# A change to a kernel

A Trainium2 kernel in Tile for eight cores. Each change is traced through the code before it is run; then its result is given, and at the end why.

## The inputs

From the reference program:

~~~python
kernel_name = 'mk_prb_d1_jaxref_r8_47fc06'
~~~

The reference program's inputs, by name, type and shape, before any split over the cores:

~~~text
L0_attn_hidden_states: bfloat16 [1, 1024, 256]
L0_attn_Wq_down: bfloat16 [64, 256]
L0_attn_bq_down: bfloat16 [64]
L0_attn_Wkv_down: bfloat16 [64, 256]
L0_attn_bkv_down: bfloat16 [64]
L0_attn_Wq_up: bfloat16 [128, 64]
L0_attn_bq_up: bfloat16 [128]
L0_attn_Wk_up: bfloat16 [128, 64]
L0_attn_bk_up: bfloat16 [128]
L0_attn_Wv_up: bfloat16 [256, 64]
L0_attn_bv_up: bfloat16 [256]
L0_attn_Wo: bfloat16 [256, 256]
L0_attn_bo: bfloat16 [256]
L0_ffn_router_w: bfloat16 [8, 256]
L0_ffn_gate_up_proj: bfloat16 [8, 256, 1024]
L0_ffn_down_proj: bfloat16 [8, 512, 256]
L0_ffn_shared_gate_w: bfloat16 [256, 512]
L0_ffn_shared_up_w: bfloat16 [256, 512]
L0_ffn_shared_down_w: bfloat16 [512, 256]
~~~

## The kernel

This version passes the check below.

~~~python
import numpy as np
import ml_dtypes
from contextlib import ExitStack
import concourse.bass as bass
import concourse.tile as tile
from concourse import mybir
BF = mybir.dt.bfloat16
F32 = mybir.dt.float32
ALU = mybir.AluOpType
ACT = mybir.ActivationFunctionType
AX = mybir.AxisListType
ENG = mybir.EngineType
bf16 = ml_dtypes.bfloat16
P = 128
NT = 8
H = 256
CAP = 64
SHIFT = 50.0
def input_shard_spec():
    return {}
def _consts():
    ident = np.eye(P, dtype=np.float32)
    tri = np.triu(np.ones((P, P), np.float32), 1)
    iota = np.broadcast_to(np.arange(256, dtype=np.float32), (P, 256))
    cpc = np.concatenate([tri, iota], 1).astype(bf16)
    inv = 1.0 / 10000.0 ** (np.arange(0, 64, 2, dtype=np.float64) / 64)
    inv = np.concatenate([inv, inv])
    tok = (np.arange(P)[None, :] * NT + np.arange(NT)[:, None]).astype(np.float64)
    ang = tok[None] * inv[:, None, None]
    c, s = np.cos(ang), np.sin(ang)
    rk = np.zeros((P, 2, NT, P), np.float32)
    for h in range(4):
        r = slice(32 * h, 32 * h + 16)
        r2 = slice(32 * h + 16, 32 * h + 32)
        d = slice(16 * h, 16 * h + 16)
        rk[r, 0], rk[r2, 0] = c[d], s[d]
        rk[r, 1], rk[r2, 1] = s[d], c[d]
    ct, sn = c.transpose(2, 1, 0), s.transpose(2, 1, 0)
    rq = np.stack([ct, sn, sn, ct], 2)
    return ident.astype(bf16), cpc, rk.astype(bf16), np.ascontiguousarray(rq).astype(bf16)
def kernel(tc, ins, outs):
    nc = tc.nc
    x_d = ins["L0_attn_hidden_states"]
    out = outs[0]
    id_np, cpc_np, rk_np, rq_np = _consts()
    id_d = nc.inline_tensor(id_np, name="identc")
    cpc_d = nc.inline_tensor(cpc_np, name="cpc")
    rk_d = nc.inline_tensor(rk_np, name="ropek")
    rq_d = nc.inline_tensor(rq_np, name="ropeq")
    eio_d = nc.inline_tensor(np.tile(np.arange(8, dtype=np.float32), (P, 2)), name="eiota")
    hof_d = nc.inline_tensor(np.array([[0.0], [256.0]], np.float32), name="halfoff")
    with ExitStack() as st:
        sb = st.enter_context(tc.sbuf_pool(name="sb", bufs=1))
        wk = st.enter_context(tc.sbuf_pool(name="wk", bufs=2))
        th_pool = st.enter_context(tc.sbuf_pool(name="thp", bufs=4))
        pt_pool = st.enter_context(tc.sbuf_pool(name="ptp", bufs=16))
        sc_ps = st.enter_context(tc.psum_pool(name="scps", bufs=2))
        ms_ps = st.enter_context(tc.psum_pool(name="msps", bufs=3))
        av_ps = st.enter_context(tc.psum_pool(name="avps", bufs=1))
        def T(shape, dt, name):
            return sb.tile(shape, dt, name=name)
        def ms(shape, dt, name):
            return ms_ps.tile(shape, dt, tag="ms", name=name)
        def flat(t):
            return t[:].rearrange("p a b -> p (a b)")
        V, A, G, PE = nc.vector, nc.scalar, nc.gpsimd, nc.tensor
        xap = x_d[0].rearrange("(p t) h -> p t h", t=NT)
        main = tc.block(schedule_with_timeline_sim=True)
        main.__enter__()
        x_sb = T([P, NT, H], BF, "x_sb")
        identt = T([P, P], BF, "ident_sb")
        ident = identt[:]
        cpc = T([P, 384], BF, "cpc_sb")
        tri, iota = cpc[:, 0:128], cpc[:, 128:384]
        ones = T([P, P], BF, "ones")
        warm = T([P, 512], BF, "warm")
        nhalf = T([P, 6], F32, "nhalf")
        dum = T([P, 2], F32, "dum")
        floor = T([1, 512], BF, "floor")
        V.memset(warm[:], 0.0)
        V.memset(dum[:], 0.0)
        V.memset(floor[:], 0.0)
        V.memset(floor[:, 0:272].rearrange("o (h d) -> o h d", d=17)[:, :, 16:17], 1e-36)
        V.memset(nhalf[:], -0.5)
        V.memset(ones[:], 1.0)
        qz = T([P, 2, 4, 2, 16], BF, "qz")
        V.memset(qz[:], 0.0)
        wu = T([P, 4, 64], BF, "wu")
        wdn = T([64, 2, H], BF, "wdn")
        bur = T([1, 2, P], BF, "bur")
        bdn = T([64, 2], BF, "bdn")
        bup = T([P, 2], BF, "bup")
        A.dma_start(out=identt[:], in_=id_d[:, :])
        A.dma_start(out=x_sb[:, 0:2, :], in_=xap[:, 0:2, :])
        A.dma_start(out=wdn[:, 0, :], in_=ins["L0_attn_Wkv_down"][:, :])
        G.dma_start(out=wu[:, 0, :], in_=ins["L0_attn_Wk_up"][:, :])
        G.dma_start(out=wu[:, 3, :], in_=ins["L0_attn_Wq_up"][:, :])
        G.dma_start(out=bdn[:, 1:2], in_=ins["L0_attn_bq_down"][:].unsqueeze(1))
        G.dma_start(out=bur[:, 1, :], in_=ins["L0_attn_bq_up"].rearrange("(o d) -> o d", o=1))
        G.dma_start(out=wu[:, 1:3, :], in_=ins["L0_attn_Wv_up"].rearrange("(c p) l -> p c l", p=P))
        pid = nc.sync.partition_id()
        half = pid % 2
        par = (pid + 9 - half * 2) % 8
        xm = T([P, 2, H], BF, "xm")
        x_own = xm[:, 0, :]
        nc.sync.dma_start(out=xm[:, 0:1, :], in_=xap[:, bass.ds(pid, 1), :])
        nc.sync.dma_start(out=wdn[:, 1, :], in_=ins["L0_attn_Wq_down"][:, :])
        A.activation(dum[:, 1:2], dum[:, 0:1], ACT.Exp)
        vaug = T([P, NT, 16, 17], BF, "vaug")
        V.memset(vaug[:, :, :, 16:17], 1.0)
        nc.sync.dma_start(out=bdn[:, 0:1], in_=ins["L0_attn_bkv_down"][:].unsqueeze(1))
        nc.sync.dma_start(out=bur[:, 0, :], in_=ins["L0_attn_bk_up"].rearrange("(o d) -> o d", o=1))
        nc.sync.dma_start(out=x_sb[:, 2:4, :], in_=xap[:, 2:4, :])
        nc.sync.dma_start(out=x_sb[:, 4:8, :], in_=xap[:, 4:8, :])
        ropeq = T([P, 4, 64], BF, "ropeq")
        rope = T([P, 2, NT * P], BF, "rope")
        nc.sync.dma_start(out=xm[:, 1:2, :], in_=xap[:, bass.ds(par, 1), :])
        wr = T([8, H], BF, "wr")
        nc.sync.dma_start(out=wr[:], in_=ins["L0_ffn_router_w"][:, :])
        nc.sync.dma_start(out=cpc[:], in_=cpc_d[:, :])
        eiota = T([P, 2, 8], F32, "eiota_sb")
        nc.sync.dma_start(out=flat(eiota), in_=eio_d[:, :])
        hof = T([P, 1], F32, "hof")
        nc.sync.dma_start(out=hof[:], in_=hof_d[bass.ds(half, 1), :].partition_broadcast(P))
        nc.sync.dma_start(out=ropeq[:].unsqueeze(1), in_=rq_d[:, bass.ds(pid, 1), :, :])
        nc.sync.dma_start(out=rope[:], in_=rk_d.rearrange("p a t q -> p a (t q)"))
        wg = [T([P, 2, 1024], BF, f"wg{e}") for e in range(4)]
        wd = [T([P, 4, H], BF, f"wd{e}") for e in range(4)]
        wsd = T([P, 4, H], BF, "wsd")
        wo = T([P, 2, H], BF, "wo")
        bo = T([1, H], BF, "bo")
        wsg = T([P, 2, 2, 512], BF, "wsg")
        nc.sync.dma_start(out=bup[:], in_=ins["L0_attn_bv_up"].rearrange("(c p) -> p c", p=P))
        nc.sync.dma_start(out=bo[:], in_=ins["L0_attn_bo"].rearrange("(o d) -> o d", o=1))
        for e in range(4):
            nc.sync.dma_start(
                out=wg[e][:],
                in_=ins["L0_ffn_gate_up_proj"].rearrange("e (c p) f -> p (e c) f", p=P)[
                    :, bass.ds(half * 8 + e * 2, 2), :
                ],
            )
        for e in range(4):
            nc.sync.dma_start(
                out=wd[e][:],
                in_=ins["L0_ffn_down_proj"].rearrange("e (c p) h -> p (e c) h", p=P)[
                    :, bass.ds(half * 16 + e * 4, 4), :
                ],
            )
        nc.sync.dma_start(out=wo[:], in_=ins["L0_attn_Wo"].rearrange("(c p) i -> p c i", p=P))
        nc.sync.dma_start(
            out=wsg[:, :, 0, :], in_=ins["L0_ffn_shared_gate_w"].rearrange("(c p) f -> p c f", p=P)
        )
        nc.sync.dma_start(
            out=wsg[:, :, 1, :], in_=ins["L0_ffn_shared_up_w"].rearrange("(c p) f -> p c f", p=P)
        )
        nc.sync.dma_start(
            out=wsd[:], in_=ins["L0_ffn_shared_down_w"].rearrange("(c p) h -> p c h", p=P)
        )
        vpid = nc.vector.partition_id()
        vpar = (vpid + 9 - (vpid % 2) * 2) % 8
        order = ExitStack()
        acc = av_ps.tile([P, 512], F32, tag="av", name="acc")
        av1 = acc[:, 0:136].rearrange("p (h d) -> p h d", d=17)
        av2 = acc[:, 136:272].rearrange("p (h d) -> p h d", d=17)
        lgp = acc[:, 272:296].rearrange("p (a b) -> p a b", a=3)
        cum = acc[:, 296:320].rearrange("p (a b) -> p a b", a=3)
        okp = acc[0:1, 320:336]
        bvp = acc[:, 336:338]
        kc = acc[:, 338:339]
        def dummy(n, cols=512):
            for _ in range(n):
                PE.matmul(acc[:, 0:cols], lhsT=warm[:, 0:128], rhs=warm[:, 0:cols], start=True, stop=True)
        def filler(n, cols=128, gate=None):
            for _ in range(n):
                PE.matmul(
                    acc[:, 384 : 384 + cols], lhsT=warm[:, 0:128],
                    rhs=(warm if gate is None else gate)[:, 0:cols],
                    start=False, stop=False, skip_group_check=True,
                )
        def accum(dst, lhsT, rhs):
            PE.matmul(dst, lhsT=lhsT, rhs=rhs, start=False, stop=False, skip_group_check=True)
        stats = T([P, 10, 6], F32, "stats")
        mv = T([P, 10, 2], F32, "mv")
        rstd = T([P, 10], F32, "rstd")
        xn = T([P, 10, H], BF, "xn")
        def src(t):
            return x_sb[:, t, :] if t < 8 else xm[:, t - 8, :]
        def stat(t):
            V.bn_stats(stats[:, t, :], src(t))
        def rs(t0, n):
            for t in range(t0, t0 + n):
                V.bn_aggr(mv[:, t, :], stats[:, t, :])
            V.tensor_scalar(rstd[:, t0 : t0 + n], mv[:, t0 : t0 + n, 1], 1e-5, None, ALU.add)
            G.tensor_tensor(rstd[:, t0 : t0 + n], rstd[:, t0 : t0 + n], nhalf[:, 0:n], ALU.pow)
        def norm(t):
            V.tensor_scalar(
                xn[:, t, :], src(t), mv[:, t, 0:1], rstd[:, t : t + 1], ALU.subtract, ALU.mult
            )
        wT = T([64, 512], BF, "wT")
        wc = T([64, H], BF, "wc")
        wst = T([64, 2, 8], F32, "wst")
        kvE = T([P, 2, 384], BF, "kvE")
        qE = T([P, 2, P], BF, "qE")
        q1 = T([P, 2, P], BF, "q1")
        q2 = T([P, 2, P], BF, "q2")
        xT = T([P, NT, 2, P], BF, "xT")
        ktok = T([P, NT, P], BF, "ktok")
        kT = T([P, 3, NT * P], BF, "kT")
        wjunk = T([64, H], BF, "wjunk")
        def transp(p):
            xp = ms([P, 2, 2, P], BF, "xp")
            for k in range(2):
                for c in range(2):
                    PE.transpose(xp[:, k, c, :], x_sb[:, 2 * p + k, c * 128 : (c + 1) * 128], ident)
            return xp
        def rawT(b, tile_):
            for c in range(2):
                PE.transpose(tile_[:, c, :], xm[:, b, c * 128 : (c + 1) * 128], ident)
        kcol = T([P, 1], F32, "kcol")
        bkp = T([1, P], BF, "bkp")
        def kmm(t, dst, lo, hi):
            for c in range(2):
                PE.matmul(dst, lhsT=xT[:, t, c, :], rhs=kvE[:, c, lo:hi], start=c == 0, stop=c == 1)
        def kfin(p, src_ps):
            V.tensor_tensor(
                ktok[:, 2 * p : 2 * p + 2, :], src_ps,
                rstd[:, 2 * p : 2 * p + 2].unsqueeze(2).broadcast_to([P, 2, P]), ALU.mult,
            )
        def kqmm(p):
            kq = ms([P, 2, P], F32, "kq")
            for k in range(2):
                kmm(2 * p + k, kq[:, k, :], 0, 128)
            return kq[:]
        def kbackT(p):
            kp = ms([P, 256], BF, "kp")
            for k in range(2):
                PE.transpose(kp[:, k * 128 : (k + 1) * 128], ktok[:, 2 * p + k, :], ident)
            return kp
        def kTe(p, kp):
            V.tensor_scalar(kT[:, 0, p * 256 : (p + 1) * 256], kp[:], kcol[:], None, ALU.add)
        def vmm(p):
            vp = ms([P, 2, H], F32, "vp")
            for k in range(2):
                kmm(2 * p + k, vp[:, k, :], 128, 384)
            return vp
        def vev(p, vp, ks=(0, 1)):
            for k in ks:
                t = 2 * p + k
                src_ps = vp[:, k, :].rearrange("p (h d) -> p h d", d=16)
                V.tensor_scalar(vaug[:, t, :, 0:16], src_ps, rstd[:, t : t + 1], None, ALU.mult)
        order.enter_context(tc.manual_schedule(engines={ENG.PE, ENG.Activation, ENG.DVE, ENG.Pool}))
        dummy(6)
        stat(0)
        stat(1)
        stat(8)
        rs(8, 1)
        rs(0, 2)
        xp0 = transp(0)
        V.tensor_copy(xT[:, 0:2], xp0[:])
        A.activation(wjunk[:], wdn[:, 0, :], ACT.Copy, scale=-1.0 / H, accum_out=wst[:, 0, 0:1])
        A.activation(wc[:], wdn[:, 0, :], ACT.Identity, bias=wst[:, 0, 0:1])
        dummy(2, 128)
        wtp = ms([64, 256], BF, "wtp")
        PE.transpose(wtp[:, 0:128], wu[:, 0, :], ident)
        A.copy(
            wT[:, 0:128].rearrange("p (h a i) -> p a h i", h=4, a=2),
            wtp[:, 0:128].rearrange("p (a h i) -> p a h i", a=2, h=4),
        )
        dummy(4, 128)
        G.tensor_copy(
            bkp[:].rearrange("o (h a i) -> o a h i", h=4, a=2),
            bur[:, 0, :].rearrange("o (a h i) -> o a h i", a=2, h=4),
        )
        cb = sc_ps.tile([P, 2, 512], F32, tag="sc", name="cb")
        cb2 = sc_ps.tile([P, 2, 512], F32, tag="sc", name="cb2")
        for c in range(2):
            PE.matmul(
                cb[:, 0, c * 128 : (c + 1) * 128], lhsT=wc[:, c * 128 : (c + 1) * 128],
                rhs=wT[:, 0:128], start=True, stop=True,
            )
        V.tensor_copy(kvE[:, :, 0:128], cb[:, 0, 0:256].rearrange("p (c k) -> p c k", c=2))
        PE.transpose(wtp[:, 128:256], wu[:, 3, :], ident)
        A.copy(wT[:, 384:512], wtp[:, 128:256])
        PE.matmul(acc[:], lhsT=ones[0:1, :], rhs=floor[:], start=True, stop=False, skip_group_check=True)
        for c in range(2):
            PE.matmul(
                cb[:, 1, c * 128 : (c + 1) * 128], lhsT=wdn[:, 1, c * 128 : (c + 1) * 128],
                rhs=wT[:, 384:512], start=True, stop=True,
            )
        A.copy(qE[:], cb[:, 1, 0:256].rearrange("p (c k) -> p c k", c=2))
        norm(8)
        stat(2)
        stat(3)
        kfin(0, kqmm(0))
        rs(2, 2)
        stat(4)
        xop = ms([P, 2, P], BF, "xop")
        for c in range(2):
            PE.transpose(xop[:, c, :], xn[:, 8, c * 128 : (c + 1) * 128], ident)
        xoT = T([P, 2, P], BF, "xoT")
        A.copy(xoT[:], xop[:])
        wtv = ms([64, 256], BF, "wtv")
        PE.transpose(wtv[:, 0:128], wu[:, 1, :], ident)
        PE.transpose(wtv[:, 128:256], wu[:, 2, :], ident)
        accum(kc, wT[:, 0:128], bdn[:, 0:1])
        accum(kc, bkp[:], ones[0:1, 0:1])
        A.copy(kcol[:], kc)
        A.copy(wT[:, 128:384], wtv[:])
        qp = cb2[:, 0, 0:128]
        PE.matmul(
            qp, lhsT=bdn[:, 1:2].broadcast_to([64, P]), rhs=wT[:, 384:512], start=True, stop=False
        )
        PE.matmul(qp, lhsT=ones[0:1, :], rhs=bur[:, 1, :], start=False, stop=False)
        xp1 = transp(1)
        for c in range(2):
            PE.matmul(qp, lhsT=xoT[:, c, :], rhs=qE[:, c, :], start=False, stop=c == 1)
        kp = kbackT(0)
        V.tensor_copy(
            qz[:, 0, :, 0, :], qp[:, 0:64].rearrange("p (h i) -> p h i", h=4)
        )
        A.copy(qz[:, 1, :, 1, :], qp[:, 64:128].rearrange("p (h i) -> p h i", h=4))
        V.tensor_scalar(kT[:, 0, 0:256], kp[:], kcol[:], None, ALU.add)
        V.tensor_copy(xT[:, 2:4], xp1[:])
        vb = ms([P, 512], F32, "vb")
        for c in range(2):
            PE.matmul(
                vb[:, c * 256 : (c + 1) * 256], lhsT=wc[:, c * 128 : (c + 1) * 128],
                rhs=wT[:, 128:384], start=True, stop=True,
            )
        A.copy(kvE[:, :, 128:384], vb[:].rearrange("p (c k) -> p c k", c=2))
        xp2 = transp(2)
        qzp = ms([P, 2, P], BF, "qzp")
        for v in range(2):
            PE.transpose(qzp[:, v, :], qz[:, v].rearrange("p h a i -> p (h a i)"), ident)
        A.copy(q1[:], qzp[:])
        A.copy(xT[:, 4:6], xp2[:])
        sps = {}
        def smm(i):
            ph, p, hp = i // 8, (i % 8) // 2, i % 2
            sp = sc_ps.tile([P, 2, 512], F32, tag="sc", name="sp")
            n = 512 if i < 14 else 256
            PE.matmul(sp[:, 0, 0:n], lhsT=warm[:, 0:128], rhs=warm[:, 0:n], start=True, stop=True)
            for k in range(2):
                ck = 2 * p + k
                cs = slice(ck * 128, (ck + 1) * 128)
                for g in range(1 if ph == 0 else 2):
                    for j in range(2):
                        r = slice(32 * (hp * 2 + j), 32 * (hp * 2 + j) + 32)
                        if ph == 0:
                            PE.matmul(
                                sp[:, j, k * 256 : (k + 1) * 256], lhsT=kT[r, 0, cs],
                                rhs=q1[r].rearrange("p g q -> p (g q)"), start=True, stop=True,
                            )
                        else:
                            PE.matmul(
                                sp[:, j, k * 256 + g * 128 : k * 256 + (g + 1) * 128],
                                lhsT=kT[r, 1 + g, cs], rhs=q2[r, g, :], start=True, stop=True,
                            )
            sps[i] = sp
        def scores(i):
            sp = sps.pop(i)
            pt = pt_pool.tile([P, 2, 2, 2, P], BF, name="pt")
            A.activation(
                pt[:].rearrange("p a b c d -> p (a b c d)"), sp[:].rearrange("p a b -> p (a b)"),
                ACT.Exp, scale=0.25, bias=-SHIFT,
            )
            return pt
        def avmm(i, pt, av):
            ph, p, hp = i // 8, (i % 8) // 2, i % 2
            for k in range(2):
                ck = 2 * p + k
                for j in range(2):
                    for g in range(2):
                        hh = g * 4 + hp * 2 + j
                        PE.matmul(
                            av[:, hh, :], lhsT=pt[:, j, k, g, :], rhs=vaug[:, ck, ph * 8 + hh, :],
                            start=False, stop=ck == 7, skip_group_check=True,
                        )
        an = T([P, 2, P], BF, "an")
        anT = T([P, 2, P], BF, "anT")
        ok = T([P, 16], BF, "ok")
        okc = T([P, 1], F32, "okc")
        flag = T([1, 1], mybir.dt.int32, "flag")
        def check(ph, av):
            u = wk.tile([P, 8], F32, name="u")
            V.tensor_scalar(u[:], av[:, :, 16], 1e36, okc[:], ALU.is_lt, ALU.mult)
            V.scalar_tensor_tensor(
                ok[:, ph * 8 : ph * 8 + 8], av[:, :, 16], 1e-30, u[:], ALU.is_gt, ALU.mult
            )
        def avnorm(ph, av):
            rc = wk.tile([P, 8], F32, name="rc")
            V.reciprocal(rc[:], av[:, :, 16])
            V.tensor_tensor(
                an[:, ph, :].rearrange("p (h d) -> p h d", d=16), av[:, :, 0:16],
                rc[:].unsqueeze(2).broadcast_to([P, 8, 16]), ALU.mult,
            )
        def glu(h_out, g_ps, u_ps, n, shp, part=2, th=None):
            if part != 1:
                th = th_pool.tile([P, 512], BF, name="th")
            a = wk.tile([P, 512], BF, name="ga")
            def v(t):
                return t[:, 0:n].rearrange("p (a b) -> p a b", b=shp)
            if part != 1:
                A.activation(v(th), g_ps, ACT.Tanh, scale=0.5)
            if part == 0:
                return th
            V.scalar_tensor_tensor(v(a), v(th), 1.0, g_ps, ALU.add, ALU.mult)
            V.scalar_tensor_tensor(h_out, v(a), 0.5, u_ps, ALU.mult, ALU.mult)
        def krope(g, lo, hi):
            G.tensor_tensor(kT[:, 1 + g, lo:hi], kT[:, 0, lo:hi], rope[:, g, lo:hi], ALU.mult)
        rt = T([P, 2, 4, 2, 16], BF, "rt")
        ta = T([P, 2, 64], BF, "ta")
        tb = T([P, 2, 64], BF, "tb")
        def qrope():
            for d, ab in ((ta, 0), (tb, 1)):
                G.tensor_tensor(
                    d[:].rearrange("p a (h i) -> p a h i", h=4),
                    qz[:, ab, :, ab, :].unsqueeze(1).broadcast_to([P, 2, 4, 16]),
                    ropeq[:, 2 * ab : 2 * ab + 2, :].rearrange("p a (h i) -> p a h i", h=4), ALU.mult,
                )
            def hv(t, k):
                return t[:, k, :].rearrange("p (h i) -> p h i", h=4)
            G.tensor_tensor(rt[:, 0, :, 0, :], hv(ta, 0), hv(tb, 0), ALU.subtract)
            G.tensor_tensor(rt[:, 0, :, 1, :], hv(tb, 0), hv(ta, 0), ALU.subtract)
            G.tensor_tensor(
                rt[:, 1], hv(ta, 1).unsqueeze(2).broadcast_to([P, 4, 2, 16]),
                hv(tb, 1).unsqueeze(2).broadcast_to([P, 4, 2, 16]), ALU.add,
            )
        def qback():
            qrp = ms([P, 2, P], BF, "qrp")
            for g in range(2):
                PE.transpose(qrp[:, g, :], rt[:, g].rearrange("p h a i -> p (h a i)"), ident)
            return qrp
        pts = {}
        kq1 = kqmm(1)
        smm(0)
        pts[0] = scores(0)
        qrope()
        stat(5)
        kfin(1, kq1)
        stat(6)
        kp1 = kbackT(1)
        smm(1)
        pts[1] = scores(1)
        xp = transp(3)
        kTe(1, kp1)
        stat(7)
        kq2 = kqmm(2)
        rs(4, 4)
        krope(0, 0, 512)
        V.tensor_copy(xT[:, 6:8], xp[:])
        smm(2)
        pts[2] = scores(2)
        rtx = ms([P, 2, 264], BF, "rtx")
        for c in range(2):
            PE.transpose(rtx[:, c, 256:264], wr[:, c * 128 : (c + 1) * 128], ident[0:8, 0:8])
        for b in range(2):
            rawT(b, rtx[:, :, b * 128 : (b + 1) * 128])
        xrT = T([P, 2, 264], BF, "xrT")
        V.tensor_copy(xrT[:], rtx[:])
        kq3 = kqmm(3)
        smm(3)
        kfin(2, kq2)
        stat(9)
        kp2 = kbackT(2)
        pts[3] = scores(3)
        for b in range(2):
            for c in range(2):
                accum(lgp[:, b, :], xrT[:, c, b * 128 : (b + 1) * 128], xrT[:, c, 256:264])
        for c in range(2):
            accum(lgp[:, 2, :], ones[:], xrT[:, c, 256:264])
        kTe(2, kp2)
        kfin(3, kq3)
        smm(4)
        rs(9, 1)
        krope(1, 0, 512)
        lg = T([P, 3, 8], F32, "lg")
        V.tensor_copy(lg[:], lgp)
        nl = T([P, 2, 8], F32, "nl")
        for b in range(2):
            V.scalar_tensor_tensor(
                nl[:, b, :], lg[:, 2, :], mv[:, 8 + b, 0:1], lg[:, b, :], ALU.mult, ALU.subtract
            )
        kp3 = kbackT(3)
        pts[4] = scores(4)
        kTe(3, kp3)
        smm(5)
        mn = T([P, 2], F32, "mn")
        V.tensor_reduce(mn[:], nl[:], AX.X, ALU.min)
        rk = T([P, 2, 8], F32, "rk")
        V.tensor_tensor(rk[:], nl[:], mn[:].unsqueeze(2).broadcast_to([P, 2, 8]), ALU.is_gt)
        sco = T([P, 2], F32, "sco")
        V.tensor_tensor(sco[:], mn[:], rstd[:, 8:10], ALU.mult)
        V.scalar_tensor_tensor(rk[:], rk[:], 100.0, eiota[:], ALU.mult, ALU.add)
        idx = T([P, 2], F32, "idx")
        V.tensor_reduce(idx[:], rk[:], AX.X, ALU.min)
        sel = T([P, 2, 8], BF, "sel")
        V.tensor_tensor(sel[:], eiota[:], idx[:].unsqueeze(2).broadcast_to([P, 2, 8]), ALU.is_equal)
        vp = vmm(0)
        A.activation(sco[:], sco[:], ACT.Tanh, scale=-0.5)
        pts[5] = scores(5)
        for c in range(2):
            accum(bvp[:, c : c + 1], ident, bup[:, c : c + 1])
            accum(bvp[:, c : c + 1], wT[:, 128 + c * 128 : 256 + c * 128], bdn[:, 0:1])
        accum(cum[:, 0, :], tri, sel[:, 0, :])
        accum(cum[:, 1, :], tri, sel[:, 1, :])
        accum(cum[:, 1, :], ones[:], sel[:, 0, :])
        for b in range(2):
            accum(cum[:, 2, :], ones[:], sel[:, b, :])
        norm(9)
        smm(6)
        pts[6] = scores(6)
        cmx = T([P, 1], F32, "cmx")
        V.tensor_reduce(cmx[:], cum[:, 2, :], AX.X, ALU.max)
        V.tensor_scalar(okc[:], cmx[:], CAP + 0.5, None, ALU.is_lt)
        rnk = T([P, 2, 8], F32, "rnk")
        V.tensor_tensor(rnk[:], cum[:, 0:2, :], sel[:], ALU.mult)
        slot = T([P, 2], F32, "slot")
        V.tensor_reduce(slot[:], rnk[:], AX.X, ALU.add)
        V.scalar_tensor_tensor(slot[:], idx[:], float(CAP), slot[:], ALU.mult, ALU.add)
        V.tensor_scalar(slot[:], slot[:], hof[:], None, ALU.subtract)
        p0 = T([P, 2, 256], BF, "p0")
        for b in range(2):
            V.tensor_scalar(p0[:, b, :], iota, slot[:, b : b + 1], None, ALU.is_equal)
        V.tensor_scalar(sco[:], sco[:], 0.5, 0.5, ALU.mult, ALU.add)
        xs = T([P, 2, H], BF, "xs")
        for b in range(2):
            V.tensor_scalar(xs[:, b, :], xn[:, 8 + b, :], sco[:, b : b + 1], None, ALU.mult)
        bv = T([P, 2], BF, "bv")
        V.tensor_copy(bv[:], bvp)
        qrp = qback()
        krope(0, 512, 1024)
        krope(1, 512, 1024)
        smm(7)
        pts[7] = scores(7)
        V.tensor_copy(q2[:], qrp[:])
        vev(0, vp, (0,))
        smm(8)
        xep = ms([P, 2, 256], F32, "xep")
        for c in range(2):
            for b in range(2):
                PE.matmul(
                    xep[:, c, :], lhsT=xs[:, b, c * 128 : (c + 1) * 128], rhs=p0[:, b, :],
                    start=b == 0, stop=b == 1,
                )
        xe = T([P, 2, 256], BF, "xe")
        V.tensor_copy(xe[:], xep[:])
        pts[8] = scores(8)
        vev(0, vp, (1,))
        hr = T([P, 4, 256], BF, "hr")
        def gmm(e):
            gu = ms([P, 2, 4, CAP], F32, "gu")
            for k in range(2):
                for f in range(4):
                    for c in range(2):
                        f0 = k * 512 + f * 128
                        PE.matmul(
                            gu[:, k, f, :], lhsT=wg[e][:, c, f0 : f0 + 128],
                            rhs=xe[:, c, e * CAP : (e + 1) * CAP], start=c == 0, stop=c == 1,
                            skip_group_check=True,
                        )
            return gu
        def gt(gu):
            return glu(None, gu[:, 0], gu[:, 1], 4 * CAP, CAP, 0)
        def gv(e, gu, th):
            glu(hr[:, :, e * CAP : (e + 1) * CAP], gu[:, 0], gu[:, 1], 4 * CAP, CAP, 1, th)
        smm(9)
        gu0 = gmm(0)
        t0 = gt(gu0)
        pts[9] = scores(9)
        smm(10)
        gu1 = gmm(1)
        gv(0, gu0, t0)
        t1 = gt(gu1)
        gu2 = gmm(2)
        gv(1, gu1, t1)
        t2 = gt(gu2)
        pts[10] = scores(10)
        smm(11)
        gu3 = gmm(3)
        gv(2, gu2, t2)
        t3 = gt(gu3)
        avmm(0, pts[0], av1)
        avmm(1, pts[1], av1)
        pts[11] = scores(11)
        smm(12)
        pts[12] = scores(12)
        vp = vmm(1)
        gv(3, gu3, t3)
        vev(1, vp)
        p0p = ms([P, 2, 2, P], BF, "p0p")
        for sl in range(2):
            for b in range(2):
                PE.transpose(p0p[:, sl, b, :], p0[:, b, sl * 128 : (sl + 1) * 128], ident)
        p0T = T([P, 2, 2, P], BF, "p0T")
        V.tensor_copy(p0T[:], p0p[:])
        smm(13)
        woT = T([P, 2, H], BF, "woT")
        wop = ms([P, 2, H], BF, "wop")
        for c in range(2):
            for o in range(2):
                PE.transpose(wop[:, c, o * 128 : (o + 1) * 128], wo[:, o, c * 128 : (c + 1) * 128], ident)
        A.copy(woT[:], wop[:])
        pts[13] = scores(13)
        ypp = ms([P, 2, H], F32, "ypp")
        y = T([P, 2, H], BF, "y")
        for sl in range(2):
            for f in range(4):
                for e in range(2):
                    ee = 2 * sl + e
                    PE.matmul(
                        ypp[64 * e : 64 * e + 64, sl, :], lhsT=hr[:, f, ee * CAP : (ee + 1) * CAP],
                        rhs=wd[ee][:, f, :], start=f == 0, stop=f == 3, skip_group_check=True,
                        tile_position=(0, 64 * e),
                    )
        V.tensor_copy(y[:], ypp[:])
        smm(14)
        pts[14] = scores(14)
        vp = vmm(2)
        avmm(2, pts[2], av1)
        avmm(3, pts[3], av1)
        yp = ms([P, H], F32, "yp")
        for sl in range(2):
            PE.matmul(yp[:], lhsT=p0T[:, sl, 1, :], rhs=y[:, sl, :], start=sl == 0, stop=sl == 1)
        ysend = T([P, H], BF, "ysend")
        V.tensor_copy(ysend[:], yp[:])
        yall = T([P, 8, H], BF, "yall")
        groups = [list(range(8))]
        with tc.collective(replica_groups=groups, shared_outs=[yall[:]], sems=1) as cc:
            inc = cc.remote_dma_broadcast_einops(
                yall[:], ysend[:], remote_sem=cc.sems[0], repeat="R p f -> S p R f"
            )
            cc.wait_inc(cc.sems[0], inc, acquire=[yall[:]])
        vev(2, vp)
        vp = vmm(3)
        smm(15)
        sgp = ms([P, 4, P], F32, "sgp")
        sup = ms([P, 4, P], F32, "sup")
        for k, dst in ((0, sgp), (1, sup)):
            for f in range(4):
                for c in range(2):
                    PE.matmul(
                        dst[:, f, :], lhsT=wsg[:, c, k, f * 128 : (f + 1) * 128], rhs=xoT[:, c, :],
                        start=c == 0, stop=c == 1,
                    )
        hs = T([P, 4, P], BF, "hs")
        ths = glu(None, sgp[:], sup[:], 512, P, 0)
        vev(3, vp)
        pts[15] = scores(15)
        avmm(4, pts[4], av1)
        avmm(5, pts[5], av1)
        avmm(6, pts[6], av1)
        avmm(7, pts[7], av1)
        avnorm(0, av1)
        check(0, av1)
        rowp = ms([1, H], F32, "rowp")
        PE.matmul(rowp[:], lhsT=ones[0:1, 0:1], rhs=bo[:], start=True, stop=False)
        for c in range(2):
            PE.matmul(rowp[:], lhsT=bv[:, c : c + 1], rhs=woT[:, c, :], start=False, stop=c == 1)
        row = T([1, H], BF, "row")
        V.tensor_copy(row[:], rowp[:])
        glu(hs[:], sgp[:], sup[:], 512, P, 1, ths)
        avmm(8, pts[8], av2)
        avmm(9, pts[9], av2)
        avmm(10, pts[10], av2)
        avmm(11, pts[11], av2)
        avmm(12, pts[12], av2)
        avmm(13, pts[13], av2)
        avmm(14, pts[14], av2)
        atp = ms([P, P], BF, "atp")
        PE.transpose(atp[:], an[:, 0, :], ident)
        V.tensor_copy(anT[:, 0, :], atp[:])
        finp = ms([P, H], F32, "finp")
        fin = finp[:]
        PE.matmul(fin, lhsT=ones[0:1, :], rhs=row[:], start=True, stop=False, skip_group_check=True)
        for sl in range(2):
            accum(fin, p0T[:, sl, 0, :], y[:, sl, :])
        for f in range(4):
            accum(fin, hs[:, f, :], wsd[:, f, :])
        accum(fin, anT[:, 0, :], woT[:, 0, :])
        avmm(15, pts[15], av2)
        avnorm(1, av2)
        check(1, av2)
        accum(okp, ones[:, 0:1], ok[:])
        V.tensor_reduce(flag[:], okp, AX.X, ALU.min)
        atp = ms([P, P], BF, "atp")
        PE.transpose(atp[:], an[:, 1, :], ident)
        V.tensor_copy(anT[:, 1, :], atp[:])
        PE.matmul(fin, lhsT=anT[:, 1, :], rhs=woT[:, 1, :], start=False, stop=True, skip_group_check=True)
        def safe_path():
            for ph in range(2):
                for hh in range(8):
                    g, h = hh // 4, hh % 4
                    r = slice(32 * h, 32 * h + 32)
                    sp = sc_ps.tile([P, 2, 512], F32, tag="sc", name="fsp")
                    for k in range(2):
                        PE.matmul(
                            sp[:, k, :], lhsT=q1[r, g, :] if ph == 0 else q2[r, g, :],
                            rhs=kT[r, 0 if ph == 0 else 1 + g, k * 512 : (k + 1) * 512],
                            start=True, stop=True,
                        )
                    m = wk.tile([P, 1], F32, name="fm")
                    V.tensor_reduce(m[:], flat(sp), AX.X, ALU.max)
                    V.tensor_scalar(m[:], m[:], -0.25, None, ALU.mult)
                    fp = wk.tile([P, 8, P], BF, name="fp")
                    A.activation(flat(fp), flat(sp), ACT.Exp, scale=0.25, bias=m[:])
                    tp = ms([P, 8, P], BF, "ftp")
                    for t in range(NT):
                        PE.transpose(tp[:, t, :], fp[:, t, :], ident)
                    fpT = wk.tile([P, 8, P], BF, name="fpT")
                    V.tensor_copy(fpT[:], tp[:])
                    fav = ms([P, 17], F32, "fav")
                    for t in range(NT):
                        PE.matmul(
                            fav[:], lhsT=fpT[:, t, :], rhs=vaug[:, t, ph * 8 + hh, :],
                            start=t == 0, stop=t == 7,
                        )
                    rc = wk.tile([P, 1], F32, name="frc")
                    V.reciprocal(rc[:], fav[:, 16:17])
                    V.tensor_scalar(
                        an[:, ph, hh * 16 : (hh + 1) * 16], fav[:, 0:16], rc[:], None, ALU.mult
                    )
            fo = ms([P, H], F32, "fo")
            PE.matmul(fo[:], lhsT=ones[0:1, :], rhs=row[:], start=True, stop=False)
            for f in range(4):
                PE.matmul(fo[:], lhsT=hs[:, f, :], rhs=wsd[:, f, :], start=False, stop=False)
            for ph in range(2):
                fat = ms([P, P], BF, "fat")
                PE.transpose(fat[:], an[:, ph, :], ident)
                V.tensor_copy(anT[:, ph, :], fat[:])
                PE.matmul(fo[:], lhsT=anT[:, ph, :], rhs=woT[:, ph, :], start=False, stop=False)
            ss = wk.tile([P, 8], F32, name="fss")
            V.tensor_scalar(ss[:], sel[:, 0, :], sco[:, 0:1], None, ALU.mult)
            for e in range(8):
                nc.sync.dma_start(
                    out=wg[e % 4][:],
                    in_=ins["L0_ffn_gate_up_proj"][e].rearrange("(c p) f -> p c f", p=P),
                )
                nc.sync.dma_start(
                    out=wd[e % 4][:],
                    in_=ins["L0_ffn_down_proj"][e].rearrange("(c p) h -> p c h", p=P),
                )
                fx = wk.tile([P, H], BF, name="fx")
                V.tensor_scalar(fx[:], xn[:, 8, :], ss[:, e : e + 1], None, ALU.mult)
                fxp = ms([P, 2, P], BF, "fxp")
                for c in range(2):
                    PE.transpose(fxp[:, c, :], fx[:, c * 128 : (c + 1) * 128], ident)
                fxT = wk.tile([P, 2, P], BF, name="fxT")
                V.tensor_copy(fxT[:], fxp[:])
                gu = sc_ps.tile([P, 2, 4, P], F32, tag="sc", name="fgu")
                for k in range(2):
                    for f in range(4):
                        for c in range(2):
                            f0 = k * 512 + f * 128
                            PE.matmul(
                                gu[:, k, f, :], lhsT=wg[e % 4][:, c, f0 : f0 + 128],
                                rhs=fxT[:, c, :], start=c == 0, stop=c == 1,
                            )
                fh = wk.tile([P, 4, P], BF, name="fh")
                glu(fh[:], gu[:, 0], gu[:, 1], 512, P)
                for f in range(4):
                    PE.matmul(
                        fo[:], lhsT=fh[:, f, :], rhs=wd[e % 4][:, f, :], start=False,
                        stop=e == 7 and f == 3,
                    )
            V.tensor_tensor(res[:], fo[:], x_own, ALU.add)
        xr = T([P, H], F32, "xr")
        V.tensor_tensor(xr[:].unsqueeze(1), yall[:, bass.ds(vpar, 1), :], xm[:, 0:1, :], ALU.add)
        res = T([P, H], BF, "res")
        V.tensor_tensor(res[:], fin, xr[:], ALU.add)
        order.close()
        main.__exit__(None, None, None)
        good = nc.values_load(flag[0:1, 0:1])
        with tc.If(good < P, preferred_fallthrough_block=False):
            safe_path()
        gat = T([P, 8, H], BF, "gat")
        with tc.collective(replica_groups=groups, shared_outs=[gat[:]], sems=1) as cc:
            inc = cc.remote_dma_broadcast_einops(
                gat[:], res[:], remote_sem=cc.sems[0], repeat="R p f -> S p R f"
            )
            cc.wait_inc(cc.sems[0], inc, acquire=[gat[:]])
        nc.sync.dma_start(out=out[0].rearrange("(p t) h -> p t h", t=NT), in_=gat[:])
~~~

## The check

Each version is built for the chip and then run in the instruction-level simulator with its race detector on. The run must end, and the outputs must be finite and agree with the reference within bounds. A version can fail by a data race, a semaphore race, a deadlock, NaN or inf, wrong values, a read of memory that it has not written, or a refusal by the build. The simulator fills memory that was never written with NaN and refuses most reads of bytes that still belong to an earlier tile. Tile gives a tile its slot at its first write; tiles of one tag take their slots in the order in which the code first writes them, while other ready work may be reordered; a deadlock over slots is found when the kernel is built.

## Change 1, to the kernel above

~~~diff
--- before.py
+++ after.py
@@ -293,25 +293,19 @@
         stat(3)
         kfin(0, kqmm(0))
         rs(2, 2)
-        stat(4)
         xop = ms([P, 2, P], BF, "xop")
         for c in range(2):
             PE.transpose(xop[:, c, :], xn[:, 8, c * 128 : (c + 1) * 128], ident)
         xoT = T([P, 2, P], BF, "xoT")
         A.copy(xoT[:], xop[:])
-        wtv = ms([64, 256], BF, "wtv")
-        PE.transpose(wtv[:, 0:128], wu[:, 1, :], ident)
-        PE.transpose(wtv[:, 128:256], wu[:, 2, :], ident)
         accum(kc, wT[:, 0:128], bdn[:, 0:1])
         accum(kc, bkp[:], ones[0:1, 0:1])
         A.copy(kcol[:], kc)
-        A.copy(wT[:, 128:384], wtv[:])
         qp = cb2[:, 0, 0:128]
         PE.matmul(
             qp, lhsT=bdn[:, 1:2].broadcast_to([64, P]), rhs=wT[:, 384:512], start=True, stop=False
         )
         PE.matmul(qp, lhsT=ones[0:1, :], rhs=bur[:, 1, :], start=False, stop=False)
-        xp1 = transp(1)
         for c in range(2):
             PE.matmul(qp, lhsT=xoT[:, c, :], rhs=qE[:, c, :], start=False, stop=c == 1)
         kp = kbackT(0)
@@ -319,63 +313,56 @@
             qz[:, 0, :, 0, :], qp[:, 0:64].rearrange("p (h i) -> p h i", h=4)
         )
         A.copy(qz[:, 1, :, 1, :], qp[:, 64:128].rearrange("p (h i) -> p h i", h=4))
-        V.tensor_scalar(kT[:, 0, 0:256], kp[:], kcol[:], None, ALU.add)
+        xp1 = transp(1)
+        kTe(0, kp)
         V.tensor_copy(xT[:, 2:4], xp1[:])
-        vb = ms([P, 512], F32, "vb")
-        for c in range(2):
-            PE.matmul(
-                vb[:, c * 256 : (c + 1) * 256], lhsT=wc[:, c * 128 : (c + 1) * 128],
-                rhs=wT[:, 128:384], start=True, stop=True,
-            )
-        A.copy(kvE[:, :, 128:384], vb[:].rearrange("p (c k) -> p c k", c=2))
-        xp2 = transp(2)
         qzp = ms([P, 2, P], BF, "qzp")
         for v in range(2):
             PE.transpose(qzp[:, v, :], qz[:, v].rearrange("p h a i -> p (h a i)"), ident)
         A.copy(q1[:], qzp[:])
+        wtv = ms([64, 256], BF, "wtv")
+        PE.transpose(wtv[:, 0:128], wu[:, 1, :], ident)
+        PE.transpose(wtv[:, 128:256], wu[:, 2, :], ident)
+        xp2 = transp(2)
+        A.copy(wT[:, 128:384], wtv[:])
         A.copy(xT[:, 4:6], xp2[:])
         sps = {}
         def smm(i):
-            ph, p, hp = i // 8, (i % 8) // 2, i % 2
-            sp = sc_ps.tile([P, 2, 512], F32, tag="sc", name="sp")
-            n = 512 if i < 14 else 256
-            PE.matmul(sp[:, 0, 0:n], lhsT=warm[:, 0:128], rhs=warm[:, 0:n], start=True, stop=True)
-            for k in range(2):
-                ck = 2 * p + k
-                cs = slice(ck * 128, (ck + 1) * 128)
-                for g in range(1 if ph == 0 else 2):
-                    for j in range(2):
-                        r = slice(32 * (hp * 2 + j), 32 * (hp * 2 + j) + 32)
-                        if ph == 0:
-                            PE.matmul(
-                                sp[:, j, k * 256 : (k + 1) * 256], lhsT=kT[r, 0, cs],
-                                rhs=q1[r].rearrange("p g q -> p (g q)"), start=True, stop=True,
-                            )
-                        else:
-                            PE.matmul(
-                                sp[:, j, k * 256 + g * 128 : k * 256 + (g + 1) * 128],
-                                lhsT=kT[r, 1 + g, cs], rhs=q2[r, g, :], start=True, stop=True,
-                            )
+            ph, t = i // 8, i % 8
+            sp = sc_ps.tile([P, 4, 256], F32, tag="sc", name="sp")
+            n = 512 if i < 6 else 128
+            PE.matmul(flat(sp)[:, 0:n], lhsT=warm[:, 0:128], rhs=warm[:, 0:n], start=True, stop=True)
+            cs = slice(t * 128, (t + 1) * 128)
+            for g in range(1 if ph == 0 else 2):
+                for h in (0, 2, 1, 3):
+                    r = slice(32 * h, 32 * h + 32)
+                    if ph == 0:
+                        PE.matmul(
+                            sp[:, h, :], lhsT=kT[r, 0, cs], rhs=q1[r].rearrange("p g q -> p (g q)"),
+                            start=True, stop=True, tile_position=(32 * h, 0),
+                        )
+                    else:
+                        PE.matmul(
+                            sp[:, h, g * 128 : (g + 1) * 128], lhsT=kT[r, 1 + g, cs], rhs=q2[r, g, :],
+                            start=True, stop=True, tile_position=(32 * h, 0),
+                        )
             sps[i] = sp
         def scores(i):
             sp = sps.pop(i)
-            pt = pt_pool.tile([P, 2, 2, 2, P], BF, name="pt")
+            pt = pt_pool.tile([P, 4, 2, P], BF, name="pt")
             A.activation(
-                pt[:].rearrange("p a b c d -> p (a b c d)"), sp[:].rearrange("p a b -> p (a b)"),
-                ACT.Exp, scale=0.25, bias=-SHIFT,
+                pt[:].rearrange("p a b c -> p (a b c)"), flat(sp), ACT.Exp, scale=0.25, bias=-SHIFT
             )
             return pt
         def avmm(i, pt, av):
-            ph, p, hp = i // 8, (i % 8) // 2, i % 2
-            for k in range(2):
-                ck = 2 * p + k
-                for j in range(2):
-                    for g in range(2):
-                        hh = g * 4 + hp * 2 + j
-                        PE.matmul(
-                            av[:, hh, :], lhsT=pt[:, j, k, g, :], rhs=vaug[:, ck, ph * 8 + hh, :],
-                            start=False, stop=ck == 7, skip_group_check=True,
-                        )
+            ph, t = i // 8, i % 8
+            for h in range(4):
+                for g in range(2):
+                    hh = g * 4 + h
+                    PE.matmul(
+                        av[:, hh, :], lhsT=pt[:, h, g, :], rhs=vaug[:, t, ph * 8 + hh, :],
+                        start=False, stop=t == 7, skip_group_check=True,
+                    )
         an = T([P, 2, P], BF, "an")
         anT = T([P, 2, P], BF, "anT")
         ok = T([P, 16], BF, "ok")
@@ -432,48 +419,53 @@
                 PE.transpose(qrp[:, g, :], rt[:, g].rearrange("p h a i -> p (h a i)"), ident)
             return qrp
         pts = {}
-        kq1 = kqmm(1)
         smm(0)
         pts[0] = scores(0)
+        kq1 = kqmm(1)
         qrope()
+        stat(4)
         stat(5)
         kfin(1, kq1)
-        stat(6)
-        kp1 = kbackT(1)
-        smm(1)
-        pts[1] = scores(1)
-        xp = transp(3)
-        kTe(1, kp1)
-        stat(7)
-        kq2 = kqmm(2)
-        rs(4, 4)
-        krope(0, 0, 512)
-        V.tensor_copy(xT[:, 6:8], xp[:])
-        smm(2)
-        pts[2] = scores(2)
         rtx = ms([P, 2, 264], BF, "rtx")
         for c in range(2):
             PE.transpose(rtx[:, c, 256:264], wr[:, c * 128 : (c + 1) * 128], ident[0:8, 0:8])
         for b in range(2):
             rawT(b, rtx[:, :, b * 128 : (b + 1) * 128])
+        smm(1)
+        pts[1] = scores(1)
+        kp1 = kbackT(1)
+        xp = transp(3)
         xrT = T([P, 2, 264], BF, "xrT")
         V.tensor_copy(xrT[:], rtx[:])
-        kq3 = kqmm(3)
-        smm(3)
-        kfin(2, kq2)
-        stat(9)
-        kp2 = kbackT(2)
-        pts[3] = scores(3)
         for b in range(2):
             for c in range(2):
                 accum(lgp[:, b, :], xrT[:, c, b * 128 : (b + 1) * 128], xrT[:, c, 256:264])
         for c in range(2):
             accum(lgp[:, 2, :], ones[:], xrT[:, c, 256:264])
+        kTe(1, kp1)
+        stat(6)
+        kq2 = kqmm(2)
+        smm(2)
+        vb = ms([P, 512], F32, "vb")
+        for c in range(2):
+            PE.matmul(
+                vb[:, c * 256 : (c + 1) * 256], lhsT=wc[:, c * 128 : (c + 1) * 128],
+                rhs=wT[:, 128:384], start=True, stop=True,
+            )
+        A.copy(kvE[:, :, 128:384], vb[:].rearrange("p (c k) -> p c k", c=2))
+        pts[2] = scores(2)
+        stat(7)
+        V.tensor_copy(xT[:, 6:8], xp[:])
+        rs(4, 4)
+        krope(0, 0, 512)
+        kq3 = kqmm(3)
+        smm(3)
+        stat(9)
+        kfin(2, kq2)
+        kp2 = kbackT(2)
+        pts[3] = scores(3)
+        rs(9, 1)
         kTe(2, kp2)
-        kfin(3, kq3)
-        smm(4)
-        rs(9, 1)
-        krope(1, 0, 512)
         lg = T([P, 3, 8], F32, "lg")
         V.tensor_copy(lg[:], lgp)
         nl = T([P, 2, 8], F32, "nl")
@@ -481,10 +473,10 @@
             V.scalar_tensor_tensor(
                 nl[:, b, :], lg[:, 2, :], mv[:, 8 + b, 0:1], lg[:, b, :], ALU.mult, ALU.subtract
             )
-        kp3 = kbackT(3)
+        kfin(3, kq3)
+        smm(4)
         pts[4] = scores(4)
-        kTe(3, kp3)
-        smm(5)
+        krope(1, 0, 512)
         mn = T([P, 2], F32, "mn")
         V.tensor_reduce(mn[:], nl[:], AX.X, ALU.min)
         rk = T([P, 2, 8], F32, "rk")
@@ -496,9 +488,11 @@
         V.tensor_reduce(idx[:], rk[:], AX.X, ALU.min)
         sel = T([P, 2, 8], BF, "sel")
         V.tensor_tensor(sel[:], eiota[:], idx[:].unsqueeze(2).broadcast_to([P, 2, 8]), ALU.is_equal)
-        vp = vmm(0)
+        kp3 = kbackT(3)
+        kTe(3, kp3)
+        smm(5)
+        pts[5] = scores(5)
         A.activation(sco[:], sco[:], ACT.Tanh, scale=-0.5)
-        pts[5] = scores(5)
         for c in range(2):
             accum(bvp[:, c : c + 1], ident, bup[:, c : c + 1])
             accum(bvp[:, c : c + 1], wT[:, 128 + c * 128 : 256 + c * 128], bdn[:, 0:1])
@@ -508,6 +502,7 @@
         for b in range(2):
             accum(cum[:, 2, :], ones[:], sel[:, b, :])
         norm(9)
+        vp = vmm(0)
         smm(6)
         pts[6] = scores(6)
         cmx = T([P, 1], F32, "cmx")
@@ -535,7 +530,6 @@
         pts[7] = scores(7)
         V.tensor_copy(q2[:], qrp[:])
         vev(0, vp, (0,))
-        smm(8)
         xep = ms([P, 2, 256], F32, "xep")
         for c in range(2):
             for b in range(2):
@@ -543,6 +537,7 @@
                     xep[:, c, :], lhsT=xs[:, b, c * 128 : (c + 1) * 128], rhs=p0[:, b, :],
                     start=b == 0, stop=b == 1,
                 )
+        smm(8)
         xe = T([P, 2, 256], BF, "xe")
         V.tensor_copy(xe[:], xep[:])
         pts[8] = scores(8)
@@ -568,8 +563,8 @@
         gu0 = gmm(0)
         t0 = gt(gu0)
         pts[9] = scores(9)
+        gu1 = gmm(1)
         smm(10)
-        gu1 = gmm(1)
         gv(0, gu0, t0)
         t1 = gt(gu1)
         gu2 = gmm(2)
@@ -595,12 +590,6 @@
         p0T = T([P, 2, 2, P], BF, "p0T")
         V.tensor_copy(p0T[:], p0p[:])
         smm(13)
-        woT = T([P, 2, H], BF, "woT")
-        wop = ms([P, 2, H], BF, "wop")
-        for c in range(2):
-            for o in range(2):
-                PE.transpose(wop[:, c, o * 128 : (o + 1) * 128], wo[:, o, c * 128 : (c + 1) * 128], ident)
-        A.copy(woT[:], wop[:])
         pts[13] = scores(13)
         ypp = ms([P, 2, H], F32, "ypp")
         y = T([P, 2, H], BF, "y")
@@ -651,15 +640,14 @@
         avmm(5, pts[5], av1)
         avmm(6, pts[6], av1)
         avmm(7, pts[7], av1)
+        woT = T([P, 2, H], BF, "woT")
+        wop = ms([P, 2, H], BF, "wop")
+        for c in range(2):
+            for o in range(2):
+                PE.transpose(wop[:, c, o * 128 : (o + 1) * 128], wo[:, o, c * 128 : (c + 1) * 128], ident)
+        A.copy(woT[:], wop[:])
         avnorm(0, av1)
         check(0, av1)
-        rowp = ms([1, H], F32, "rowp")
-        PE.matmul(rowp[:], lhsT=ones[0:1, 0:1], rhs=bo[:], start=True, stop=False)
-        for c in range(2):
-            PE.matmul(rowp[:], lhsT=bv[:, c : c + 1], rhs=woT[:, c, :], start=False, stop=c == 1)
-        row = T([1, H], BF, "row")
-        V.tensor_copy(row[:], rowp[:])
-        glu(hs[:], sgp[:], sup[:], 512, P, 1, ths)
         avmm(8, pts[8], av2)
         avmm(9, pts[9], av2)
         avmm(10, pts[10], av2)
@@ -667,6 +655,13 @@
         avmm(12, pts[12], av2)
         avmm(13, pts[13], av2)
         avmm(14, pts[14], av2)
+        glu(hs[:], sgp[:], sup[:], 512, P, 1, ths)
+        rowp = ms([1, H], F32, "rowp")
+        PE.matmul(rowp[:], lhsT=ones[0:1, 0:1], rhs=bo[:], start=True, stop=False)
+        for c in range(2):
+            PE.matmul(rowp[:], lhsT=bv[:, c : c + 1], rhs=woT[:, c, :], start=False, stop=c == 1)
+        row = T([1, H], BF, "row")
+        V.tensor_copy(row[:], rowp[:])
         atp = ms([P, P], BF, "atp")
         PE.transpose(atp[:], an[:, 0, :], ident)
         V.tensor_copy(anT[:, 0, :], atp[:])
~~~

### Trace

1. The hunks in order.
 - a: `stat(4)` and the `wtv` block leave their early place, and `transp(1)` moves after `kbackT(0)`. This alters tag `ms`.
 - b: `vb` moves out; `wtv` and `xp2` now follow `qzp`.
 - c: `smm`, `scores` and `avmm` go from (chunk pair, head pair) to (one chunk, four heads). `sp` becomes `[P, 4, 256]` in tag `sc`, `pt` becomes `[P, 4, 2, P]`, and `tile_position=(32 * h, 0)` is added.
 - d: `kq1`, `stat`, `rtx`, `kp1`, `xp`, `vb`, `kq2`, `kq3`, `kp3` and `vmm(0)` are reordered.
 - e: `xep` comes before `smm(8)`, and `gmm(1)` before `smm(10)`.
 - f: `wop`, the `hs` glu and `rowp` move later.

2. Can tag `ms`, with three slots, close a cycle under the manual per-engine order? The first trips are xp0, wtp, kq, xop, kp, xp1, qzp, wtv, xp2.
 - xop needs xp0, freed by `V.tensor_copy(xT[:, 0:2], xp0[:])`.
 - kp needs wtp, freed by `A.copy(wT[:, 384:512], ...)`.
 - xp1 needs kq, freed by `kfin(0, ...)`.
 - qzp needs xop, freed by `A.copy(xoT[:], xop[:])`.
 - wtv needs kp, freed by `kTe(0, kp)`. That waits on `kcol` and, in VectorE order, on the `qz` copy; both depend only on earlier PE work.
 - xp2 needs xp1, freed by the `xT[:, 2:4]` copy.
 None of these waits on a later PE instruction.

3. The middle of `ms` is kq1, rtx, kp1, xp, kq2, vb, kq3, kp2, kp3, vp, qrp, xep.
 - kq1 needs qzp (the q1 copy). rtx needs wtv (the wT copy). kp1 needs xp2 (the xT 4:6 copy, ahead of `scores(0)`).
 - xp needs kq1 (kfin 1). kq2 needs rtx (the xrT copy). vb needs kp1 (kTe 1).
 - kq3 needs xp, whose copy sits after `stat(7)` and waits on no later PE work.
 - kp2 needs kq2 (`kfin(2, kq2)`, itself after `rs(4, 4)`).
 - kp3 needs vb or kq2, and vb's A.copy precedes `scores(2)`. vp needs kp2 (`kTe(2, kp2)`). qrp needs kq3 (`kfin(3, kq3)`), and xep needs kp3 (`kTe(3, kp3)`, printed before `smm(5)`).
 No cycle appears here.

4. The tail of `ms`: gu0 needs qrp, gu1 xep, gu2 vp, gu3 gu0.
 - Then vmm(1) needs gu1, p0p gu2, ypp gu3 (`gv(3, gu3, t3)` is printed first), vmm(2) vp(1), yp p0p, vmm(3) ypp, sgp yp, sup vp(2) and wop vp(3).
 - rowp needs a slot of sgp, sup or wop: wop's is freed by `A.copy(woT[:], wop[:])`, the other two by the moved `glu(hs[:], ...)`. That line is printed before rowp and has only `check(0)` and `avnorm(0)` ahead of it on VectorE; these follow `avmm(7)`, which is already issued.
 - The first atp and finp take the other two of these slots, and the second atp needs rowp.
 The queue of three holds throughout.

5. Are the moved values written before they are read?
 - `kvE[:, :, 128:384]` is written by the copy before `scores(2)`, and `vmm(0)` comes after `norm(9)`.
 - `wT[:, 128:384]` is written before the `vb` and `bvp` matmuls.
 - `woT` is copied before `rowp` and the final matmuls. `rstd` 4 to 7 comes from `rs(4, 4)` before `kfin(2)`; stats 4, 5, 6 and 7 are all printed before it.
 - `row` and `hs` precede `fin`.

6. Does the new chunk indexing agree with its data?
 - Trip i=0 reads `kT` columns 0:128 (kTe 0), and i=2 reads 256:384 (kTe 1). Trip i=4 reads 512:640 (kTe 2), and i=6 reads 768:896 (kTe 3, printed before `smm(5)`).
 - For i=15, t=7 and ph=1, it reads 896:1024 of the `krope(·, 512, 1024)` output, issued before `smm(7)`.
 - `avmm(2)` reads `vaug` chunk 2, filled by `vev(1, vp)` earlier. `avmm(4)` and `avmm(5)` need vev(2), and `avmm(6)` and `avmm(7)` need vev(3); all are printed earlier.
 - Layout: `sp[:, h, g*128+q]` flattens to `pt[:, h, g, q]`, and `avmm` takes `hh = g * 4 + h`. Numbers agree, and all 1024 fp32 are written before the exp.

7. Tag `sc` has two slots of 4096 bytes, the same as before. `sp0` needs cb and `sp1` needs cb2, both read earlier. `smm(2)` needs `scores(0)`, and so on; `smm(i)` always follows `scores(i-2)` in print order. The refill on two slots is sound.

8. Which banks and row tiles does the new `smm` touch? One `sp` tile is 4 × 256 × 4 = 4096 bytes, two banks. Heads 0 and 1 take bytes 0 to 2047, which is bank 0. Heads 2 and 3 take bank 1. The stationary operand is `kT[r, 0, cs]` with r starting at 32h, K=32, so heads 0, 1, 2 and 3 occupy row tiles 0, 32, 64 and 96.
 - Trip i=0 issues h=0 (rows 0, bank 0), h=2 (rows 64, bank 1), h=1 (rows 32, bank 0), h=3 (rows 96, bank 1).
 - Each writes 128 output partitions, so all quadrants of its bank.

9. Is h=0 finished with bank 0 when h=1 begins? The Trainium skill's TensorE page states that matmuls on distinct row groups run concurrently, about 4 ns apart in start. An N=256 matmul streams for over 100 ns warm. One intervening h=2 therefore leaves h=1 starting some 8 ns after h=0, with both writing bank 0. The order `(0, 2, 1, 3)` separates the two by one instruction, not by completion.

10. Does anything order them? Both are TensorE instructions, so only queue order applies between them. The Trainium skill's PSUM page says different row tiles may not access one bank at the same time, that software must synchronise them, and that two such writes raise a collision or give silently wrong sums. No wait, drain or separate tile lies between h=0 and h=1; disjoint columns do not help, since the unit is bank × quadrant.

11. Contrast with the removed body: `sp[:, j, ...]` with r = 32·(2hp+j) puts row tile 2hp only in bank 0 and 2hp+1 only in bank 1, so each bank saw a single row tile. In ph=1 the new body repeats the sharing: bank 0 gets rows 0, 32, 0, 32 over g. The leading warm matmul uses all 128 rows, so it does not share the array with a row tile. All sixteen `smm` calls carry the fault, from `smm(0)` on.

12. Weighing: the slot queues show no cycle, and indices and first writes agree. The one fault is two row tiles writing one PSUM bank unordered, in every scores tile. The forecast is a PSUM bank conflict reported as a data race. The remaining doubt is whether the detector tracks row tiles on one engine.

Verdict before the run: it fails with a data race (chance of passing: 27 in 100).

### Result

The version failed with a data race.

~~~text
concourse.bass_interp.WorkerRaceCondition: Worker process crashed during simulation: 1 (exit code 1), 2 (exit code 1), 3 (exit code 1), 4 (exit code 1), 5 (exit code 1), 6 (exit code 1), 7 (exit code 1), 8 (exit code 1)
Worker 1 raised bass_rust.PsumBankConflict: PSUM bank conflict (core 0): PE WRITE(sp_321) and the earlier PE WRITE(sp_321) both use PSUM bank 0, partitions 0-31, and nothing orders them: the earlier instruction is PE instruction #102 and engine PE is only synchronized with PE instructions through #86. PSUM collision: two Tensor Engine matmuls from different row tiles (stationary operands at SBUF partitions 0 and 32, tiling mode 32x128) write the same PSUM bank quadrant (partitions 0-127 and 0-127) without ordering. The PE array runs different row tiles of one tiling mode concurrently; on trn2  [cut]
Prior Instruction I-323 :  PE Matmult wait:S[Activation_88]>=10 out=[dt.float32@sp_321_set:[[1024, 128], [1, 256]]] in=[dt.bfloat16@q1_207_set:[[256, 32], [1, 256]], dt.bfloat16@kT_211_set:[[3072, 32], [1, 128]]] start_tensor_calc=True stop_tensor_calc=True tile_size=(32, 128) tile_position=(0, 0) ldweights=False  layer=timed_kernel
Current Instruction I-325 :  PE Matmult out=[dt.float32@sp_321_set+256:[[1024, 128], [1, 256]]] in=[dt.bfloat16@q1_207_set+8192:[[256, 32], [1, 256]], dt.bfloat16@kT_211_set+98304:[[3072, 32], [1, 128]]] start_tensor_calc=True stop_tensor_calc=True tile_size=(32, 128) tile_position=(32, 0) ldweights=False  layer=timed_kernel
Prior Instruction Traceback:
File "kernel.py", line 422, in kernel
smm(0)
File "kernel.py", line 340, in smm
PE.matmul(
~~~

## Trying a fix

Steps 8 to 10 already found this fault. The message matches: I-323 is head 0 with `tile_position=(0, 0)`, I-325 is head 1 with (32, 0) and output offset +256, both in bank 0 of `sp_321`. Its cut text is not needed. One row tile per bank avoids the conflict.

~~~diff
--- before.py
+++ after.py
@@ -83,4 +83,8 @@
         V.memset(floor[:, 0:272].rearrange("o (h d) -> o h d", d=17)[:, :, 16:17], 1e-36)
         V.memset(nhalf[:], -0.5)
+        hm = T([P, 2], F32, "hm")
+        V.memset(hm[:], 0.0)
+        for h in range(4):
+            V.memset(hm[32 * h : 32 * h + 32, h % 2 : h % 2 + 1], 1.0)
         V.memset(ones[:], 1.0)
         qz = T([P, 2, 4, 2, 16], BF, "qz")
@@ -202,6 +206,6 @@
         kvE = T([P, 2, 384], BF, "kvE")
         qE = T([P, 2, P], BF, "qE")
-        q1 = T([P, 2, P], BF, "q1")
-        q2 = T([P, 2, P], BF, "q2")
+        q1 = T([P, 2, 2, P], BF, "q1")
+        q2 = T([P, 2, 2, P], BF, "q2")
         xT = T([P, NT, 2, P], BF, "xT")
         ktok = T([P, NT, P], BF, "ktok")
@@ -320,5 +324,6 @@
         for v in range(2):
             PE.transpose(qzp[:, v, :], qz[:, v].rearrange("p h a i -> p (h a i)"), ident)
-        A.copy(q1[:], qzp[:])
+        for j in range(2):
+            V.tensor_scalar(q1[:, j], qzp[:], hm[:, j : j + 1], None, ALU.mult)
         wtv = ms([64, 256], BF, "wtv")
         PE.transpose(wtv[:, 0:128], wu[:, 1, :], ident)
@@ -336,14 +341,15 @@
             for g in range(1 if ph == 0 else 2):
                 for h in (0, 2, 1, 3):
-                    r = slice(32 * h, 32 * h + 32)
+                    b, j = h // 2, h % 2
+                    r = slice(64 * b, 64 * b + 64)
                     if ph == 0:
                         PE.matmul(
-                            sp[:, h, :], lhsT=kT[r, 0, cs], rhs=q1[r].rearrange("p g q -> p (g q)"),
-                            start=True, stop=True, tile_position=(32 * h, 0),
+                            sp[:, h, :], lhsT=kT[r, 0, cs], rhs=q1[r, j].rearrange("p g q -> p (g q)"),
+                            start=True, stop=True, tile_position=(64 * b, 0),
                         )
                     else:
                         PE.matmul(
-                            sp[:, h, g * 128 : (g + 1) * 128], lhsT=kT[r, 1 + g, cs], rhs=q2[r, g, :],
-                            start=True, stop=True, tile_position=(32 * h, 0),
+                            sp[:, h, g * 128 : (g + 1) * 128], lhsT=kT[r, 1 + g, cs], rhs=q2[r, j, g, :],
+                            start=True, stop=True, tile_position=(64 * b, 0),
                         )
             sps[i] = sp
@@ -529,5 +535,6 @@
         smm(7)
         pts[7] = scores(7)
-        V.tensor_copy(q2[:], qrp[:])
+        for j in range(2):
+            V.tensor_scalar(q2[:, j], qrp[:], hm[:, j : j + 1], None, ALU.mult)
         vev(0, vp, (0,))
         xep = ms([P, 2, 256], F32, "xep")
@@ -691,5 +698,5 @@
                     for k in range(2):
                         PE.matmul(
-                            sp[:, k, :], lhsT=q1[r, g, :] if ph == 0 else q2[r, g, :],
+                            sp[:, k, :], lhsT=q1[r, h % 2, g, :] if ph == 0 else q2[r, h % 2, g, :],
                             rhs=kT[r, 0 if ph == 0 else 1 + g, k * 512 : (k + 1) * 512],
                             start=True, stop=True,
~~~

Heads 0 and 1 now use the 64-row tile at 0 and bank 0; heads 2 and 3 use the one at 64 and bank 1. Masked queries zero the other head's rows, so sums keep their values. Risks are the 64-row tile at partition 64, the q1 evacuation moved to VectorE, and a later fault the race hid. Extra SBUF is about 1 KiB per partition, PSUM is unchanged, so a pass is likely. Chance of passing: 82 in 100.

The patched version passed the check.

The pass confirms that one row tile per bank removes the conflict; the patched version was not run on a chip. The patch cures the fault and keeps the one-chunk, four-head layout. It gives up four 32-row tiles for two 64-row ones, half of each moving operand zeros, and replaces two evacuations by four VectorE multiplies. Whether the run took `safe_path`, with its changed query operand, is not shown. The check reported no other fault.

## Why change 1 failed

The rule comes from the Trainium skill's PSUM page and the message: different row tiles may not write one PSUM bank × quadrant concurrently, and TensorE queue order does not prevent it.

Before the change each bank of a tile was written by one row tile, apart from the warm matmul on all 128 rows, so queue order sufficed.

A chip would be harmed: the PSUM page measured error 1004 at four or more fp32 columns, and these matmuls write at least 128.

The trace in hindsight. Steps 8 to 10 decided it. Step 11 correctly found what had protected the older body.

One step is false. Step 4 says the `hs` glu "has only `check(0)` and `avnorm(0)` ahead of it on VectorE"; `vev(3, vp)` and all earlier VectorE work also precede it. The slot conclusion is unaffected.

The result settles step 12's doubt: the detector does track row tiles on one engine. The patched version keeps the reorderings, so the slot and first-write findings of steps 2 to 5 held in its run, with the `qzp` slot now freed by VectorE. It also keeps the chunk and head indexing of step 6, whose values agreed with the reference.

To carry over. When matmuls that use only part of the array's rows are regrouped, list for each PSUM bank × quadrant which row tiles (stationary start partitions) write it; two different ones of one tiling mode with only queue order between them can collide, even in disjoint columns and with another matmul issued between.
